# A change to a kernel

A Trainium2 kernel in raw Bass. Each change is traced through the code before it is run; then its result is given, and at the end why.

## The inputs

The reference program's inputs, by name, type and shape:

~~~text
x: float32 [8, 1024, 512]
ctx_1024: float32 [8, 1024, 512]
g_xattn: float32 [1]
g_ffn: float32 [1]
L0_xattn_w_q: float32 [512, 512]
L0_xattn_w_k: float32 [512, 512]
L0_xattn_w_v: float32 [512, 512]
L0_ffn_W1: float32 [2048, 512]
L0_ffn_b1: float32 [2048]
L0_ffn_W2: float32 [512, 2048]
L0_ffn_b2: float32 [512]
~~~

## The kernel

This version passes the check below. Parts that the changes do not touch are left out, as marked.

~~~python
from contextlib import ExitStack
import math
import concourse.bass as bass
from concourse import mybir
ALU = mybir.AluOpType
ACT = mybir.ActivationFunctionType
AX = mybir.AxisListType
F32 = mybir.dt.float32
F16 = mybir.dt.float16
I32 = mybir.dt.int32
P = 128
HI, LO = 0, 1
PASSES = ((HI, HI), (LO, HI), (HI, LO))
def gated_block(nc, x, ctxT, g_xattn, g_ffn, wqT, wkT, wv, w1T, b1c, w2T, b2, out):
    B, _, NQ, DC, QS = ctxT.shape
    S = NQ * QS
    N, D = x.shape
    FC = b1c.shape[1]
    NT = N // P
    TB = S // P
    BODY = 2 * TB
    TURNS = NT // BODY
    GT = 4
    NG = NT // GT
    EPS = 1e-5
    NEG = -3.0e38
    XN = 2.0 ** 10
    YN = 2.0 ** 8
    TOP = 2.0 ** 13
    TOP_V = 2.0 ** 11
    T_DOWN = 2.0 ** -18
    V_DOWN = 2.0 ** -18
    P_UP = 2.0 ** 14
    G_TOP = 2.0 ** 14
    TINY = 2.0 ** -40
# ... lines 36 to 38 left out
    with es:
        def sb(name, shape, dt=F32):
            return es.enter_context(nc.sbuf_tensor(name, shape, dt))
        def ps(name, shape, dt=F32):
            return es.enter_context(nc.psum_tensor(name, shape, dt))
        def sem(name):
            return es.enter_context(nc.semaphore(name))
# ... lines 46 to 48 left out
        ctx_s = sb("ctx_s", [P, 2, 2, DC, S], F16)
        tT = sb("tT", [P, 2, 2, DC, 2 * P], F16)
        v_s = sb("v_s", [P, 2, 2, TB, D], F16)
        xnT = sb("xnT", [P, 2, 2, DC, 2 * P], F16)
        x_ring = sb("x_ring", [P, 8, D])
        xn_both = sb("xn_both", [P, 2, 2, D])
        xn32 = xn_both[:, 0]
        xn_s = xn_both[:, 1].rearrange("p r d -> p (r d)").bitcast(F16).rearrange("p (r a d) -> p r a d", r=2, a=2)
        p32 = sb("p32", [P, S])
        p_s = sb("p_s", [P, 2, 2, S], F16)
        pT = sb("pT", [P, 2, 2, TB, P], F16)
        w1_s = sb("w1_s", [P, DC, FC * P], F16)
        v_work = sb("v_work", [P, 8192], F16)
        vr = sb("vr", [P, 3, D // 2])
        WR = 2
        WCH = 1024
        w_in = sb("w_in", [P, WR, WCH])
        g32 = sb("g32", [P, 2, 4 * P])
        w_neg = g32[:, 1].bitcast(F16)
        b2_row = sb("b2_row", [P, D])
        b1_s = sb("b1_s", [P, FC])
        causal = sb("causal", [P, P])
        ones = sb("ones", [P, P])
        dg = g32[:, 0, 0:2 * P].rearrange("p (w n) -> p w n", w=2)
        ident = g32[:, 0, 2 * P:3 * P]
        bn6 = sb("bn6", [P, 2, 6])
        mv = sb("mv", [P, 2, 2])
        var_s = sb("var_s", [P, 2])
        rstd = sb("rstd", [P, 2])
        minus_half = sb("minus_half", [P, 1])
        negmax = sb("negmax", [P, 2])
        ebias = sb("ebias", [P, 2])
        rowsum = sb("rowsum", [P, 2])
        rinv = sb("rinv", [P, 2])
        osc = sb("osc", [P, 2])
        cmax = sb("cmax", [P, NQ + 1])
        ccol = sb("ccol", [P, 1])
        sc = sb("sc", [P, 40])
        esc = sb("esc", [P, 2])
        fsc = sb("fsc", [P, 2])
        csc = sb("csc", [P, 1])
        wsum = sb("wsum", [P, 16])
        wtot = sb("wtot", [P, 2])
        wqk_in = ctx_s[:, 1, :, :, :].rearrange("p a c s -> p (a c s)").bitcast(F32) \
            .rearrange("p (w c d) -> p w c d", w=2, c=DC)
        prod_in = v_s[:, 1, :, :, :].rearrange("p a t d -> p (a t d)").bitcast(F32) \
            .rearrange("p (w c d) -> p w c d", w=2, c=DC)
        wv32 = prod_in[:, 0]
        raw_q = raw[:, :].rearrange("p (q c s) -> p q c s", q=NQ, c=DC)
        wvt = v_work[:, 0:4096].rearrange("p (a k c n) -> p a k c n", a=2, k=4, c=2)
        ctx_sums = v_work[:, 4096:6144].rearrange("p (a k c n) -> p a k c n", a=2, k=4, c=2)
        sums32 = v_work[:, 6144:8192].bitcast(F32).rearrange("p (k c n) -> p k c n", k=4, c=2)
        wvt32 = prod_in[:, 1].rearrange("p c d -> p (c d)").rearrange("p (k c n) -> p k c n", k=4, c=2)
        w2_s = raw[:, :].bitcast(F16).rearrange("p (f d) -> p f d", d=D)
        x2_in = v_work[:, :].bitcast(F32).rearrange("p (t d) -> p t d", d=D)
        yT = [ctx_s[:, g].rearrange("p a c s -> p (a c s)")[:, 0:14 * 4 * P]
              .rearrange("p (a o c n) -> p a o c n", a=2, o=7, c=2) for g in range(2)]
        v_old = v_s[:, 0].rearrange("p a t d -> p (a t d)")
        g_s = v_old.rearrange("p (r j a n) -> p r j a n", r=2, j=4, a=2)
        g32n = xnT[:, :].rearrange("p r a c n -> p (r a c n)").bitcast(F32).rearrange("p (j n) -> p j n", j=4)
        rr = tT[:, :].rearrange("p r a c n -> p (r a c n)").bitcast(F32).rearrange("p (j n) -> p j n", j=4)
        R1, R2, R3, R5 = range(4)
        v_new = v_s[:, 1].rearrange("p a t d -> p (a t d)")
        rows8 = [flat.bitcast(F32).rearrange("p (o n) -> p o n", o=8)
                 for flat in (v_old[:, 0:4096], pT[:, :].rearrange("p r a j n -> p (r a j n)"), v_new[:, 0:4096],
                              w_in[:, :, :].rearrange("p r n -> p (r n)")[:, 0:2048].bitcast(F16))]
        rows7 = [flat.rearrange("p (a o n) -> p a o n", a=2, o=7)
                 for flat in (v_old[:, 4096:7680], p_s[:, :].rearrange("p r a n -> p (r a n)")[:, 0:3584],
                              v_new[:, 4096:7680],
                              xn_both[:, :, :, :].rearrange("p w r d -> p (w r d)").bitcast(F16)[:, 0:3584])]
        y_out = x_ring[:, 0:4]
        w1v = w1_s[:, :].rearrange("p (d c) (m b n) -> p d c m b n", d=2, c=2, m=FC // 2, b=2)
        wS = [half for t in (wv_s, a_s)
              for half in (t[:, 0].rearrange("p c d -> p (c d)"), t[:, 1].rearrange("p c d -> p (c d)"))]
        wS = [half.rearrange("p (c m n) -> p c m n", c=2, m=FC // 2) for half in wS]
        s_ps = ps("s_ps", [P, S])
        e_ps = ps("e_ps", [P, S])
        v_ps = ps("v_ps", [P, D])
        t_ps = ps("t_ps", [P, 2, 2 * P])
        o_ps = ps("o_ps", [P, D])
        m_ps = ps("m_ps", [P, D])
        a_ps = y_ps = [s_ps[:, 0:D], s_ps[:, D:2 * D], e_ps[:, 0:D], e_ps[:, D:2 * D]]
        vp_a, vp_b, vp_c = e_ps[:, 0:D // 2], v_ps[:, 0:D // 2], e_ps[:, D:D + D // 2]
        vp_b0 = e_ps[:, D + D // 2:2 * D]
        bank_a, bank_b, bank_c = [v_ps[:, :], o_ps[:, :]], m_ps[:, :], t_ps[:, :, :].rearrange("p a n -> p (a n)")
        x_in = [sem(f"x_in{i}") for i in range(8)]
        ctx_in = [sem(f"ctx_in{q}") for q in range(NQ)]
        w_qk_in = [sem(f"w_qk_in{c}") for c in range(DC)]
        w_v_in, small_in, b1_in, b2_in = sem("w_v_in"), sem("small_in"), sem("b1_in"), sem("b2_in")
        consts = sem("consts")
        a_mm, wqk_max, a_bound, a_bound_all = sem("a_mm"), sem("wqk_max"), sem("a_bound"), sem("a_bound_all")
        wmax, w_diag, wmax_all = sem("wmax"), sem("w_diag"), sem("wmax_all")
        link = sem("link")
        wv_scaled, wv_hi, wv_split = sem("wv_scaled"), sem("wv_hi"), sem("wv_split")
        a_scaled, a_hi, a_split = sem("a_scaled"), sem("a_hi"), sem("a_split")
        tanh_done = sem("tanh_done")
        ctx_max, ctx_col, ctx_diag = sem("ctx_max"), sem("ctx_col"), sem("ctx_diag")
        ctx_max_all, ctx_scaled = sem("ctx_max_all"), sem("ctx_scaled")
        ctx_hi, ctx_split = sem("ctx_hi"), sem("ctx_split")
        bn_done, aggr_done, ln_var, ln_rstd = sem("bn_done"), sem("aggr_done"), sem("ln_var"), sem("ln_rstd")
        xn_ready, xn_hi, xn_lo = sem("xn_ready"), sem("xn_hi"), sem("xn_lo")
        x_turned = [sem(f"x_turned{i}") for i in range(2)]
        turn_issued, turn_free = sem("turn_issued"), sem("turn_free")
        wvt_made, wvt_hi, wvt_split = sem("wvt_made"), sem("wvt_hi"), sem("wvt_split")
        sums_made, sums_hi, sums_split = sem("sums_made"), sem("sums_hi"), sem("sums_split")
        vp_mm = [None] + [sem(f"vp{k}_mm") for k in range(1, 8)]
        vr_out, vb_sum, vb_hi, vb_split = sem("vr_out"), sem("vb_sum"), sem("vb_hi"), sem("vb_split")
        t_mm, t_hi, t_split = sem("t_mm"), sem("t_hi"), sem("t_split")
        v_mm, v_hi, v_split = sem("v_mm"), sem("v_hi"), sem("v_split")
        s_mm, s_masked, s_max, s_bias = sem("s_mm"), sem("s_masked"), sem("s_max"), sem("s_bias")
        p_exp, p_hi, p_split = sem("p_exp"), sem("p_hi"), sem("p_split")
        p_turned = [sem(f"p_turned{i}") for i in range(2)]
        p_turn_issued = sem("p_turn_issued")
        pv_mm, o_inv, o_scaled, o_done = sem("pv_mm"), sem("o_inv"), sem("o_scaled"), sem("o_done")
        x2_stored = [sem(f"x2_stored{i}") for i in range(8)]
        w_loaded = [sem(f"w_loaded{i}") for i in range(WR)]
        w_late = [sem(f"w_late{i}") for i in range(3)]
        w_summed, w_total, w_total_all, w_thresh = sem("w_summed"), sem("w_total"), sem("w_total_all"), sem("w_thresh")
        w_negs, w_ternary = sem("w_negs"), sem("w_ternary")
        x2_loaded = [sem(f"x2_loaded{i}") for i in range(12)]
        x2_biased = sem("x2_biased")
        y_bn, y_aggr, y_var, y_rstd, y_rows = sem("y_bn"), sem("y_aggr"), sem("y_var"), sem("y_rstd"), sem("y_rows")
        y_comb, y_hi, y_lo = sem("y_comb"), sem("y_hi"), sem("y_lo")
        y_turned = [sem(f"y_turned{i}") for i in range(2)]
        w1_sums = sem("w1_sums")
        h_mm = [None] + [sem(f"h{k}_mm") for k in range(1, 8)]
        r1_out, r2_out, r3_out, r5_out = sem("r1_out"), sem("r2_out"), sem("r3_out"), sem("r5_out")
        c11_sum, c12_sum, c22_sum, c21_read = sem("c11_sum"), sem("c12_sum"), sem("c22_sum"), sem("c21_read")
        g_act, g_hi, g_split = sem("g_act"), sem("g_hi"), sem("g_split")
        y_mm, y_done = sem("y_mm"), sem("y_done")
        y_stored, X2_ALL = x2_stored[0:4], 16 * (NT // 8 + 1)
        (C_TANH0, C_TANH1, C_G0, C_G1, C_WMAX, C_BMAX, C_MA, C_PA, C_PW, C_PG, C_SA, C_SW, C_SG,
         C_EA, C_FW, C_FG, C_TH1, C_NTH1, C_TH2, C_NTH2, C_CM, C_CP, C_CR, C_ALLA) = range(24)
        def col(c, n=1):
            return sc[:, c:c + n]
        C_ALLW = C_ALLA + 2
        wmx = col(C_ALLW + 2, 2 * DC).rearrange("p (w c) -> p w c", w=2)
        wmp, wbound = col(C_ALLW + 2 + 2 * DC, DC), col(C_ALLW + 2 + 3 * DC)
        MAXES = m_ps[:, 0:2 * P]
        BOUND = m_ps[:, 2 * P:2 * P + 1]
        TOTALS = m_ps[:, P:P + 2]
        WARM = 8
        ctx_batches = ctxT
        LN_LEAD, XT_LEAD, T_LEAD = 5, 4, 2
        FIRST_SLOT = -LN_LEAD
        PLAIN = 2
        NP = (NT - PLAIN * TB) // 2
        SPLIT_AT, PRE_AT, MAIN_AT, LAST_AT = (TB * (PLAIN - 1) + n for n in (4, 5, 6, 7))
        FIRST_SPLITS = {5: (0,), 6: (1, 2), 7: (3,)}
        def pair(t, at):
            u, odd = divmod(t - at, 2)
            return u if not odd and 0 <= u < NP else None
        def ctx_landed(batch, q):
            return 16 * (batch + 1 - q % 2)
        def pair_at(u):
            b, q = PLAIN + u // NQ, u % NQ
            return b, q, b % 2
        def nth_of(u, n):
            return 3 * u + n
        V11, V22, V21 = 1, 2, 3
        B12_DONE, BD_DONE, B21_DONE = 1, 2, 3
        EARLY_MAX = {2: (1, 0), 3: (1, 2)}
        MAX_AT = {2: (1, (1,)), 3: (1, (3,)), 8: (2, (0, 1)), 10: (2, (2,)), 11: (2, (3,))}
        for b in range(PLAIN + 1, B):
            for q, at in enumerate((-3, -1, 1, 3)):
                MAX_AT[TB * (b - 1) + at] = (b, (q,))
        SCALE_AT = {TB * (b - 1) + 4: b for b in range(1, B)}
        W_PLAN = {**{t: "S" for t in range(TB, 2 * TB)}, **{t: "S" for t in range(2 * TB + 1, 3 * TB + 1)},
                  **{t: "T" for t in (29, 30, 32, 37, 38, 40, 45, 46, 53, 54, 55, 56)}}
        TOTAL_SLOTS = {2 * TB: 0, 3 * TB + 1: 1}
        W_LATE = 4
        LATE_UNIT = {0: (0, 1), 1: (2,), 2: (3,)}
        def w_late_at(j):
            return (p32[:, :], p_s[:, 0].rearrange("p a s -> p (a s)").bitcast(F32),
                    p_s[:, 1].rearrange("p a s -> p (a s)").bitcast(F32))[j % 3]
        W_CHUNKS = [(src, dst, k) for src, dst in ((w1T, w1_s), (w2T, w2_s)) for k in range(DC * FC * P // WCH)]
        W_FIRST = NQ * (B - 1 - PLAIN)
        NW = len(W_CHUNKS)
        W_STEPS = []
        for at, kinds in W_PLAN.items():
            for kind in kinds:
                W_STEPS.append((at, kind, sum(k == kind for _, k, _ in W_STEPS)))
        def w_turn(t, kind):
            return [(m, n) for m, (at, k, n) in enumerate(W_STEPS) if at == t and k == kind]
        def w_dst(n):
            _, dst, k = W_CHUNKS[n]
            return dst[:, :, :].rearrange("p a n -> p (a n)")[:, k * WCH:(k + 1) * WCH]
        def w_junk(n):
            return w1_s[:, :].rearrange("p a n -> p (a n)")[:, n % (NW // 2) * WCH:(n % (NW // 2) + 1) * WCH]
        PV0 = 2
        O0 = 1
        def p_turned_by(it, s):
            return it * (BODY // 2) * 32 + (s // 2 + 2) * 32
        def turned_before(it, s):
            return it * BODY * 16 + 16 * ((s + LN_LEAD) - (s + LN_LEAD) % 2)
        NU, UG = NG * 4, 4
        ORDER = (0, 2, 1, 3)
        TILE = (0, 2, 1, 3)
        FIRST_Y = NT - 7
        B22, B11, B21, T1, T2, T3, T4 = range(7)
        def rows_at(q):
            n = 0 if q < 2 else 3 if q == 2 else 1 + q % 2
            return rows8[n], rows7[n]
        def x2_at(g, i):
            return x_ring[:, 4 + i] if g % 3 == 2 else x2_in[:, (i, (6, 4, 7, 5)[i])[g % 3]]
        X2_SPARE = ctx_s[:, 0].rearrange("p a c s -> p (a c s)")[:, 14 * 4 * P:16 * 4 * P].bitcast(F32)
        def x2_first(e):
            g, i = e // GT, TILE[e % GT]
            if g:
                return x2_at(g, i)
            return (X2_SPARE, g32[:, 1], x_ring[:, 0], x_ring[:, 1])[e]
        def rows_step(g):
            return 0 if g == 1 else 4 * g - 5
        EARLY = 6
        ROWS_Q0 = {rows_step(g): g for g in range(2, NG)}
        ROWS_Q1 = {0: 1, **{rows_step(g) + 1: g for g in range(2, NG)}}
        BIAS = {2: 0, 4: 1, **{rows_step(g) + 2: g for g in range(2, NG)}}
        def t_bank(s):
            if s == -1:
                return o_ps[:, :].rearrange("p (a n) -> p a n", a=2)
            if s == 0:
                return e_ps[:, 0:D].rearrange("p (a n) -> p a n", a=2)
            return t_ps[:, :, :]
        def o_bank(last, s):
            return e_ps[:, 0:D] if last and s == BODY else o_ps[:, :]
        def v_diagonal(par, a, q):
            return v_s[:, par, a, 2 * q:2 * q + 2].rearrange("p t (h n) -> p (t h) n", h=2)[:, 0:4:3]
        block = es.enter_context(nc.Block())
        @block.sync
        def _(sp):
            def load_x(tile):
                sp.dma_start(x_ring[:, tile], x_tiles[tile]).then_inc(x_in[tile], 16)
            for c in range(DC):
                sp.dma_start(wqk_in[:, 0, c], wqT[:, c]).then_inc(w_qk_in[c], 16)
                if c == 0:
                    load_x(0)
            for t in range(2, 4):
                load_x(t)
            def load_ctx(batch, q):
                sp.wait_ge(ctx_split, NQ * (batch - 1) + q + 1)
                if batch > PLAIN:
                    sp.wait_ge(sums_made, 4 * (NQ * (batch - 1 - PLAIN) + q + 1))
                sp.dma_start(raw_q[:, q], ctx_batches[batch][:, q]).then_inc(ctx_in[q], 16)
            def load_weights(m):
                if m >= WR:
                    _, kind, n = W_STEPS[m - WR]
                    sp.wait_ge(w_summed if kind == "S" else w_ternary, n + 1)
                src, _, k = W_CHUNKS[W_STEPS[m][2]]
                sp.dma_start(w_in[:, m % WR], src[:, k * WCH:(k + 1) * WCH]).then_inc(w_loaded[m % WR], 16)
            def load_late(j):
                n = NW - W_LATE + j
                if j == 0:
                    sp.wait_ge(p_split, NT)
                elif j < 3:
                    sp.wait_ge(p_turned[0], p_turned_by(0, NT - 2))
                    sp.wait_ge(p_turned[1], p_turned_by(0, NT - 1))
                else:
                    sp.wait_ge(w_ternary, NW - W_LATE + 1)
                src, _, k = W_CHUNKS[n]
                sp.dma_start(w_late_at(j), src[:, k * WCH:(k + 1) * WCH]).then_inc(w_late[j % 3], 16)
            def load_first(e):
                i = TILE[e]
                if e == 1:
                    sp.wait_ge(w_ternary, NW - W_LATE - 1)
                if e >= 2:
                    sp.wait_ge(x2_stored[e - 2], 16 * (NT // 8 + 1))
                sp.dma_start(x2_first(e), out_tiles[i]).then_inc(x2_loaded[i], 16)
            def load_second(i):
                sp.dma_start(x2_at(1, i), out_tiles[GT + i]).then_inc(x2_loaded[GT + i], 16)
            def load_group(g):
                for i in TILE:
                    u = g % 3 * GT + i
                    sp.dma_start(x2_at(g, i), out_tiles[g * GT + i]).then_inc(x2_loaded[u], 16)
            def turn(k, r, dst):
                sp.wait_ge(xn_lo, k + 1)
                sp.sem_inc(turn_issued, 1)
                for a in (HI, LO):
                    sp.dma_start_transpose(dst[:, a], xn_s[:, r, a]).then_inc(x_turned[r], 16)
            def turn_row(it, s, last=False):
                t = it * BODY + s
                k = t + XT_LEAD
                if s + XT_LEAD >= 4:
                    sp.wait_ge(t_mm, k - 2)
                    sp.sem_inc(turn_free, 1)
                pr, q = ((s + XT_LEAD) // 2) % 2, (s + XT_LEAD) % 2
                turn(k, s % 2, xnT[:, pr, :, :, q * P:(q + 1) * P])
            def turn_y(q):
                sp.wait_ge(y_lo, q + 1)
                dst = yT[q // 2 % 2].rearrange("p a o c n -> p (a o c) n")[:, :, q % 2 * P:(q % 2 + 1) * P]
                sp.dma_start_transpose(dst, rows_at(q)[1].rearrange("p a o n -> p (a o n)")).then_inc(y_turned[q % 2], 16)
            def turn_p(it, s):
                r, w = s % 2, s % TB + 1
                sp.wait_ge(p_split, it * BODY + s + 1)
                sp.sem_inc(p_turn_issued, 1)
                sp.wait_ge(pv_mm, it * BODY + s - 1 + PV0)
                sp.sem_inc(p_turn_issued, 1)
                for a in (HI, LO):
                    sp.dma_start_transpose(pT[:, r, a, 0:w], p_s[:, r, a, 0:w * P]).then_inc(p_turned[r], 16)
            def slot(it, s, last=False):
                t = it * BODY + s
                if t > 1 and (not last or t + XT_LEAD < NT):
                    turn_row(it, s, last)
                if not last or t + 6 < NT:
                    sp.wait_ge(x2_stored[(s + 6) % 8], it * (BODY // 8) * 16 + ((s - 2) // 8 + 2) * 16)
                    sp.dma_start(x_ring[:, (s + 6) % 8], x_tiles[t + 6]).then_inc(x_in[(s + 6) % 8], 16)
                u = pair(t, PRE_AT)
                if u is not None and u + NQ < NP:
                    load_ctx(PLAIN + 1 + u // NQ, u % NQ)
                if last and t == NT - 8:
                    sp.wait_ge(s_mm, NT - TB)
# ... lines 359 to 380 left out
                if t == 1:
                    for q in range(NQ):
                        load_ctx(1, q)
                for q in FIRST_SPLITS.get(t - 1, ()):
                    load_ctx(2, q)
            for i in range(8):
# ... lines 387 to 493 left out
            def y_scale(e):
                r = (e + 1) % 2
                pool.wait_ge(y_var, e + 1)
                g.tensor_tensor(rstd[:, r:r + 1], var_s[:, r:r + 1], minus_half[:, :], ALU.pow).then_inc(y_rstd, 1)
# ... lines 498 to 506 left out
            def y_lower(q):
                r8, r7 = rows_at(q)
                pool.wait_ge(y_hi, q + 1)
                g.tensor_tensor(r7[:, LO].rearrange("p o n -> p (o n)"), r8[:, 1:8].rearrange("p o n -> p (o n)"),
                                r7[:, HI].rearrange("p o n -> p (o n)"), ALU.subtract).then_inc(y_lo, 1)
            def add_bias(e):
                x2 = x2_at(e // GT, TILE[e % GT])
                pool.wait_ge(y_rows, e + 1)
                if e == 0:
                    pool.wait_ge(vp_mm[4], NP)
                    pool.wait_ge(w_ternary, NW)
                g.tensor_tensor(x2, x2_first(e), b2_row[:, :], ALU.add).then_inc(x2_biased, 1)
            def last_sum(U):
                pool.wait_ge(r5_out, U + 1)
                pool.wait_ge(r3_out, U + 1)
                g.tensor_tensor(rr[:, R3], rr[:, R3], rr[:, R5], ALU.add).then_inc(c22_sum, 1)
# ... lines 523 to 564 left out
        def _(act):
# ... lines 566 to 572 left out
            def ctx_upper(batch, par, q):
                act.wait_ge(ctx_scaled, batch + 1)
                cols = slice(q * 2 * P, (q + 1) * 2 * P)
                a.activation(ctx_s[:, par, HI, :, cols], raw_q[:, q], ACT.Copy,
                             scale=csc[:, :]).then_inc(ctx_hi, 1)
            def weight_parts_upper():
                act.wait_ge(wvt_made, 4)
                a.activation(wvt[:, HI].rearrange("p k c n -> p (k c n)"), wvt32[:, :].rearrange("p k c n -> p (k c n)"),
                             ACT.Copy, scale=col(C_SW)).then_inc(wvt_hi, 1)
            def ctx_parts_upper(u):
                act.wait_ge(sums_made, 4 * u + 4)
                act.wait_ge(vp_mm[3], u)
                a.activation(ctx_sums[:, HI].rearrange("p k c n -> p (k c n)"),
                             sums32[:, :].rearrange("p k c n -> p (k c n)"), ACT.Copy,
                             scale=csc[:, :]).then_inc(sums_hi, 1)
            def v_first(u):
                act.wait_ge(vp_mm[1], u + 1)
                if u:
                    act.wait_ge(vb_split, nth_of(u - 1, BD_DONE))
                a.activation(vr[:, 0], vp_a, ACT.Copy).then_inc(vr_out, 1)
            def v_second(u):
                act.wait_ge(vp_mm[6], u + 1)
                if u:
                    act.wait_ge(vb_split, nth_of(u - 1, B21_DONE))
                a.activation(vr[:, 2], vp_a, ACT.Copy).then_inc(vr_out, 1)
            def v_third(u):
                act.wait_ge(vp_mm[5], u + 1)
                a.activation(vr[:, 1], vp_a, ACT.Copy).then_inc(vr_out, 1)
            def v12_upper(u):
                _, q, par = pair_at(u)
                act.wait_ge(vp_mm[3], u + 1)
                a.activation(v_s[:, par, HI, 2 * q, D // 2:D], vp_a, ACT.Copy, scale=V_DOWN).then_inc(vb_hi, 1)
            def vd_upper(u):
                _, q, par = pair_at(u)
                act.wait_ge(vb_sum, nth_of(u, V11))
                act.wait_ge(vb_sum, nth_of(u, V22))
                a.activation(v_diagonal(par, HI, q), vr[:, 0:2], ACT.Copy, scale=V_DOWN).then_inc(vb_hi, 1)
            def v21_upper(u):
                _, q, par = pair_at(u)
                act.wait_ge(vb_sum, nth_of(u, V21))
                a.activation(v_s[:, par, HI, 2 * q + 1, 0:D // 2], vr[:, 2], ACT.Copy, scale=V_DOWN).then_inc(vb_hi, 1)
# ... lines 614 to 625 left out
            def sum_weight(m, n):
                act.wait_ge(w_loaded[m % WR], 16 * (m // WR + 1))
                a.activation(w_junk(n), w_in[:, m % WR], ACT.Abs, accum_out=wsum[:, n:n + 1]).then_inc(w_summed, 1)
            def t_upper(it, s):
                pr, h = ((s + T_LEAD) // 2) % 2, s % 2
                act.wait_ge(t_mm, it * BODY + s + T_LEAD + 1)
                a.activation(tT[:, pr, HI, 2 * h:2 * h + 2], t_bank(s), ACT.Copy, scale=T_DOWN).then_inc(t_hi, 1)
            def rows_upper(it, s):
                k = it * BODY + s + LN_LEAD
                r = (s + LN_LEAD) % 2
                act.wait_ge(xn_ready, k + 1)
                if s + LN_LEAD >= 2:
                    act.wait_ge(x_turned[r], turned_before(it, s))
                a.activation(xn_s[:, r, HI], xn32[:, r], ACT.Copy).then_inc(xn_hi, 1)
            def v_upper(it, s):
                j, par = (s + 1) % TB, ((s + 1) // TB) % 2
                act.wait_ge(v_mm, it * BODY + s + 2)
                a.activation(v_s[:, par, HI, j], v_ps[:, :], ACT.Copy, scale=V_DOWN).then_inc(v_hi, 1)
            def slot(it, s, last=False):
# ... lines 645 to 661 left out
                if not last or t + LN_LEAD < NT:
                    rows_upper(it, s)
                for q in FIRST_SPLITS.get(t, ()):
                    ctx_upper(1, 1, q)
                if t == 4:
                    weight_parts_upper()
                if t + 1 < PLAIN * TB:
                    v_upper(it, s)
                if t == 1:
# ... lines 671 to 683 left out
            def unit_copy(U):
                act.wait_ge(h_mm[1], U + 1)
                a.activation(rr[:, R1], bank_a[U % 2], ACT.Copy).then_inc(r1_out, 1)
# ... lines 687 to 698 left out
            def wv_bound():
                act.wait_ge(w_v_in, 16 * DC)
                a.activation(wv_s[:, HI], wv32, ACT.Abs, accum_out=col(C_WMAX)).then_inc(wmax, 1)
            def ctx_bound(h):
                act.wait_ge(ctx_in[2 * h], 16)
                ins = a.activation(ctx_s[:, 0, HI].rearrange("p c s -> p (c s)")[:, h * DC * S // 2:(h + 1) * DC * S // 2],
                                   raw[:, h * DC * S // 2:(h + 1) * DC * S // 2], ACT.Abs, accum_out=cmax[:, h:h + 1])
                if h:
                    ins.then_inc(ctx_max, 1)
# ... lines 708 to 736 left out
            def gelu(U, n, j, half, src):
                f = U % UG * 4 + j
                a.activation(g32n[:, j, half * 2 * P:(half + 1) * 2 * P], src, ACT.Gelu, bias=b1_s[:, f:f + 1],
                             scale=1.0 / YN).then_inc(g_act, 1)
            def upper(U, n, needs):
                j = ORDER[n]
                act.wait_ge(g_act, 8 * U + needs)
                a.activation(g_s[:, U % 2, j, HI], g32n[:, j], ACT.Copy, scale=col(C_SG)).then_inc(g_hi, 1)
            def halves(src, p):
                return src[:, p * 2 * P:(p + 1) * 2 * P]
# ... lines 747 to 791 left out
        def _(dve):
            v = nc.vector
            links = [0]
            def linked(ins):
                links[0] += 1
                ins.then_inc(link, 1)
                dve.wait_ge(link, links[0])
            def power_scale(mx, pw, scale, top):
                linked(v.tensor_scalar(mx, mx, TINY, None, ALU.max))
                linked(v.tensor_scalar(pw.bitcast(I32), mx.bitcast(I32), 0x7F800000, None, ALU.bitwise_and))
                linked(v.reciprocal(scale, pw))
                linked(v.tensor_scalar(scale, scale, top, None, ALU.mult))
            def ctx_lower(batch, par, q):
                dve.wait_ge(ctx_hi, 4 * batch + q + 1)
                cols = slice(q * 2 * P, (q + 1) * 2 * P)
                v.scalar_tensor_tensor(out=ctx_s[:, par, LO, :, cols], in0=raw_q[:, q], scalar=csc[:, :],
                                       in1=ctx_s[:, par, HI, :, cols], op0=ALU.mult,
                                       op1=ALU.subtract).then_inc(ctx_split, 1)
            def weights_max(c):
                dve.wait_ge(w_qk_in[c], 32)
                v.tensor_reduce(wmx[:, :, c], wqk_in[:, :, c], AX.X, ALU.max,
                                apply_absolute_value=True).then_inc(wqk_max, 1)
            def bound_product():
                dve.wait_ge(wqk_max, DC)
                linked(v.tensor_tensor(wmp[:, :], wmx[:, 0], wmx[:, 1], ALU.mult))
                v.tensor_reduce(wbound[:, :], wmp[:, :], AX.X, ALU.add).then_inc(a_bound, 1)
            def scale_product():
                dve.wait_ge(a_bound_all, 1)
                linked(v.tensor_copy(col(C_MA), BOUND))
                power_scale(col(C_MA), col(C_PA), col(C_SA), TOP)
                v.tensor_scalar(col(C_EA), col(C_PA), 1.0 / (XN * T_DOWN * TOP * TOP_V * math.sqrt(D)), None,
                                ALU.mult).then_inc(a_scaled, 1)
            def product_lower():
                for m in range(DC):
                    dve.wait_ge(a_hi, m + 1)
                    v.scalar_tensor_tensor(out=a_s[:, LO, m], in0=a_ps[m], scalar=col(C_SA), in1=a_s[:, HI, m],
                                           op0=ALU.mult, op1=ALU.subtract).then_inc(a_split, 1)
            def wv_max():
                dve.wait_ge(b1_in, 16)
                v.tensor_reduce(col(C_BMAX), b1_s[:, :], AX.X, ALU.max, apply_absolute_value=True).then_inc(wmax, 1)
                dve.wait_ge(wmax, 2)
                for w in range(2):
                    v.tensor_scalar(dg[:, w], ident[:, :], col(C_WMAX + w), None, ALU.mult).then_inc(w_diag, 1)
            def scale_wv():
                dve.wait_ge(wmax_all, 1)
                linked(v.tensor_reduce(col(C_ALLW, 2), MAXES.rearrange("p (w n) -> p w n", w=2), AX.X, ALU.max))
                linked(v.tensor_scalar(col(C_ALLW + 1), col(C_ALLW + 1), float(D), None, ALU.add))
                power_scale(col(C_ALLW, 2), col(C_PW, 2), col(C_SW, 2), TOP_V)
                v.tensor_scalar(col(C_SG), col(C_SG), G_TOP / TOP_V, None, ALU.mult).then_inc(wv_scaled, 1)
            def gates():
                dve.wait_ge(tanh_done, 1)
                linked(v.tensor_scalar(col(C_FW), col(C_PW), col(C_TANH0), 1.0 / (P_UP * V_DOWN * TOP_V * TOP_V),
                                       ALU.mult, ALU.mult))
                linked(v.tensor_scalar(col(C_FG), col(C_PG), col(C_TANH1), 1.0 / G_TOP, ALU.mult, ALU.mult))
                dve.wait_ge(b2_in, 16)
                linked(v.tensor_scalar(b2_row[:, :], b2_row[:, :], col(C_TANH1), None, ALU.mult))
                linked(v.tensor_scalar(fsc[:, 0:1], col(C_FW), col(C_CP), None, ALU.mult))
            def wv_lower():
                dve.wait_ge(wv_hi, 1)
                v.scalar_tensor_tensor(out=wv_s[:, LO], in0=wv32, scalar=col(C_SW), in1=wv_s[:, HI],
                                       op0=ALU.mult, op1=ALU.subtract).then_inc(wv_split, 1)
            def ctx_quarter(batch, q):
                dve.wait_ge(ctx_in[q], ctx_landed(batch, q))
                return v.tensor_reduce(cmax[:, q:q + 1], raw[:, q * DC * QS:(q + 1) * DC * QS], AX.X, ALU.max,
                                       apply_absolute_value=True)
            def weight_parts_lower(h):
                dve.wait_ge(wvt_hi, 1)
                k = slice(2 * h, 2 * h + 2)
                v.scalar_tensor_tensor(out=wvt[:, LO, k].rearrange("p k c n -> p (k c n)"),
                                       in0=wvt32[:, k].rearrange("p k c n -> p (k c n)"), scalar=col(C_SW),
                                       in1=wvt[:, HI, k].rearrange("p k c n -> p (k c n)"), op0=ALU.mult,
                                       op1=ALU.subtract).then_inc(wvt_split, 1)
            def ctx_parts_lower(u):
                dve.wait_ge(sums_hi, u + 1)
                v.scalar_tensor_tensor(out=ctx_sums[:, LO].rearrange("p k c n -> p (k c n)"),
                                       in0=sums32[:, :].rearrange("p k c n -> p (k c n)"), scalar=csc[:, :],
                                       in1=ctx_sums[:, HI].rearrange("p k c n -> p (k c n)"), op0=ALU.mult,
                                       op1=ALU.subtract).then_inc(sums_split, 1)
            def v11(u):
                dve.wait_ge(vp_mm[2], u + 1)
                dve.wait_ge(vr_out, nth_of(u, 1))
                v.tensor_tensor(vr[:, 0], vr[:, 0], vp_b if u else vp_b0, ALU.add).then_inc(vb_sum, 1)
            def v22(u):
                dve.wait_ge(vp_mm[7], u + 1)
                dve.wait_ge(vr_out, nth_of(u, 3))
                v.tensor_tensor(vr[:, 1], vr[:, 1], vp_c, ALU.add).then_inc(vb_sum, 1)
            def v21(u):
                dve.wait_ge(vp_mm[4], u + 1)
                dve.wait_ge(vr_out, nth_of(u, 2))
                v.tensor_tensor(vr[:, 2], vr[:, 2], vp_c, ALU.add).then_inc(vb_sum, 1)
            def v12_lower(u):
                _, q, par = pair_at(u)
                dve.wait_ge(vb_hi, nth_of(u, B12_DONE))
                v.scalar_tensor_tensor(out=v_s[:, par, LO, 2 * q, D // 2:D], in0=vp_a, scalar=V_DOWN,
                                       in1=v_s[:, par, HI, 2 * q, D // 2:D], op0=ALU.mult,
                                       op1=ALU.subtract).then_inc(vb_split, 1)
            def vd_lower(u):
                _, q, par = pair_at(u)
                dve.wait_ge(vb_hi, nth_of(u, BD_DONE))
                v.scalar_tensor_tensor(out=v_diagonal(par, LO, q), in0=vr[:, 0:2], scalar=V_DOWN,
                                       in1=v_diagonal(par, HI, q), op0=ALU.mult,
                                       op1=ALU.subtract).then_inc(vb_split, 1)
            def v21_lower(u):
                _, q, par = pair_at(u)
                dve.wait_ge(vb_hi, nth_of(u, B21_DONE))
                v.scalar_tensor_tensor(out=v_s[:, par, LO, 2 * q + 1, 0:D // 2], in0=vr[:, 2], scalar=V_DOWN,
                                       in1=v_s[:, par, HI, 2 * q + 1, 0:D // 2], op0=ALU.mult,
                                       op1=ALU.subtract).then_inc(vb_split, 1)
            def ctx_diagonal(batch):
                dve.wait_ge(ctx_max, batch + 1)
                v.tensor_reduce(ccol[:, :], cmax[:, :], AX.X, ALU.max).then_inc(ctx_col, 1)
                dve.wait_ge(ctx_col, batch + 1)
                v.tensor_scalar(dg[:, 0], ident[:, :], ccol[:, :], None, ALU.mult).then_inc(ctx_diag, 1)
            def scale_first_ctx():
                dve.wait_ge(ctx_max_all, 1)
                linked(v.tensor_reduce(col(C_CM), MAXES[:, 0:P], AX.X, ALU.max))
                power_scale(col(C_CM), col(C_CP), col(C_CR), TOP_V)
                v.tensor_copy(csc[:, :], col(C_CR)).then_inc(ctx_scaled, 1)
                linked(v.tensor_scalar(esc[:, 0:1], col(C_EA), col(C_CP), None, ALU.mult))
            def ln_variance(k, r):
                v.bn_aggr(mv[:, r], bn6[:, r]).then_inc(aggr_done, 1)
                dve.wait_ge(aggr_done, k + 1)
                v.tensor_scalar(var_s[:, r:r + 1], mv[:, r, 1:2], EPS, XN ** -2, ALU.add, ALU.mult).then_inc(ln_var, 1)
            def ln_rows(k, r, src, free):
                dve.wait_ge(ln_rstd, k + 1)
                if free:
                    dve.wait_ge(xn_lo, k - 1)
                v.tensor_scalar(xn32[:, r], src, mv[:, r, 0:1], rstd[:, r:r + 1], ALU.subtract,
                                ALU.mult).then_inc(xn_ready, 1)
            def ctx_scale(batch, par, nth):
                dve.wait_ge(ctx_max_all, batch + 1)
                def after(ins, n):
                    ins.then_inc(link, 1)
                    dve.wait_ge(link, nth * 4 + links[0] + n)
                after(v.tensor_reduce(col(C_CM), MAXES[:, 0:P], AX.X, ALU.max), 1)
                after(v.tensor_scalar(col(C_CP).bitcast(I32), col(C_CM).bitcast(I32), 0x7F800000, None,
                                      ALU.bitwise_and), 2)
                after(v.reciprocal(col(C_CR), col(C_CP)), 3)
                v.tensor_scalar(esc[:, par:par + 1], col(C_EA), col(C_CP), None, ALU.mult)
                v.tensor_scalar(fsc[:, par:par + 1], col(C_FW), col(C_CP), None, ALU.mult)
                after(v.tensor_scalar(csc[:, :], col(C_CR), TOP_V, None, ALU.mult), 4)
                v.tensor_copy(col(C_CR), csc[:, :]).then_inc(ctx_scaled, 1)
            def t_lower(it, s):
                pr, h = ((s + T_LEAD) // 2) % 2, s % 2
                dve.wait_ge(t_hi, it * BODY + s + T_LEAD + 1)
                v.scalar_tensor_tensor(out=tT[:, pr, LO, 2 * h:2 * h + 2], in0=t_bank(s), scalar=T_DOWN,
                                       in1=tT[:, pr, HI, 2 * h:2 * h + 2], op0=ALU.mult,
                                       op1=ALU.subtract).then_inc(t_split, 1)
            def v_lower(it, s):
                j, par = (s + 1) % TB, ((s + 1) // TB) % 2
                dve.wait_ge(v_hi, it * BODY + s + 2)
                v.scalar_tensor_tensor(out=v_s[:, par, LO, j], in0=v_ps[:, :], scalar=V_DOWN,
                                       in1=v_s[:, par, HI, j], op0=ALU.mult,
                                       op1=ALU.subtract).then_inc(v_split, 1)
            def first_stats(k):
                dve.wait_ge(x_in[k], 16)
                if k >= 2:
                    dve.wait_ge(xn_ready, k - 1)
                v.bn_stats(bn6[:, k % 2], x_ring[:, k]).then_inc(bn_done, 1)
                dve.wait_ge(bn_done, k + 1)
                ln_variance(k, k % 2)
            def first_rows(k):
                ln_rows(k, k % 2, x_ring[:, k], False)
            def slot(it, s, last=False):
                t = it * BODY + s
                live = not last or t < NT
                i, r = s % TB, s % 2
                split, pre, main, tail = pair(t, SPLIT_AT), pair(t, PRE_AT), pair(t, MAIN_AT), pair(t, LAST_AT)
                terns = w_turn(t, "T")
                k, rk = t + LN_LEAD, (s + LN_LEAD) % 2
                norm = not last or k < NT
                y_row = t - FIRST_Y if last and FIRST_Y <= t < FIRST_Y + EARLY else None
                if live:
                    dve.wait_ge(s_mm, t + 1)
                    diag = s_ps[:, i * P:(i + 1) * P]
                    v.tensor_tensor(diag, diag, causal[:, :], ALU.add).then_inc(s_masked, 1)
                    dve.wait_ge(s_masked, t + 1)
                    v.tensor_reduce(negmax[:, r:r + 1], s_ps[:, 0:(i + 1) * P], AX.X, ALU.max,
                                    negate=True).then_inc(s_max, 1)
                    dve.wait_ge(s_max, t + 1)
                    par = (s // TB) % 2
                    v.tensor_scalar(ebias[:, r:r + 1], negmax[:, r:r + 1], esc[:, par:par + 1], None,
                                    ALU.mult).then_inc(s_bias, 1)
                if norm:
                    src = x_ring[:, (s + LN_LEAD) % 8]
                    dve.wait_ge(x_in[(s + LN_LEAD) % 8], it * 2 * 16 + ((s + LN_LEAD) // 8 + 1) * 16)
                    v.bn_stats(bn6[:, rk], src).then_inc(bn_done, 1)
                    dve.wait_ge(bn_done, k + 1)
                    ln_variance(k, rk)
                if pre is not None:
                    ctx_parts_lower(pre)
                if last and t == NT - 1:
                    unit_copy(0)
                    weight_sums(3)
                if live:
                    dve.wait_ge(p_hi, t + 1)
                    v.scalar_tensor_tensor(out=p_s[:, r, LO, 0:(i + 1) * P], in0=p32[:, 0:(i + 1) * P], scalar=P_UP,
                                           in1=p_s[:, r, HI, 0:(i + 1) * P], op0=ALU.mult,
                                           op1=ALU.subtract).then_inc(p_split, 1)
                if not last or t < NT - T_LEAD:
                    t_lower(it, s)
                if tail is not None:
                    v21(tail)
                if norm:
                    ln_rows(k, rk, src, s + LN_LEAD >= 2)
                if tail is not None:
                    v21_lower(tail)
                if pre is not None:
                    v11(pre)
                if main is not None:
                    v22(main)
                    v12_lower(main)
                    vd_lower(main)
                if y_row is not None:
                    y_stats(y_row)
                if t in (5, 6):
                    weight_parts_lower(t - 5)
                if t == 0:
                    gates()
                if t == 1:
                    ctx_lower(0, 0, 2)
                if t in EARLY_MAX:
                    ctx_quarter(*EARLY_MAX[t])
                if t + 1 < PLAIN * TB:
                    v_lower(it, s)
                for m, n in terns:
                    ternary(m, n, w_in[:, m % WR], w_loaded[m % WR], 16 * (m // WR + 1))
                if last and t == NT - 1:
                    unit_first(0)
                if last and t == NT - 2:
                    weight_sums(0)
                    weight_sums(1)
                if last and t == NT:
                    unit_second(0)
                    lower(0, 0)
                if s >= 1:
                    q = (s - 1) % 2
                    v.reciprocal(rinv[:, q:q + 1], rowsum[:, q:q + 1]).then_inc(o_inv, 1)
                    dve.wait_ge(o_inv, t)
                    par = ((s - 1) // TB) % 2
                    v.tensor_scalar(osc[:, q:q + 1], rinv[:, q:q + 1], fsc[:, par:par + 1], None,
                                    ALU.mult).then_inc(o_scaled, 1)
                    dve.wait_ge(o_scaled, t)
                    dve.wait_ge(pv_mm, t + PV0)
                    v.scalar_tensor_tensor(out=x_ring[:, (s - 1) % 8], in0=o_bank(last, s), scalar=osc[:, q:q + 1],
                                           in1=x_ring[:, (s - 1) % 8], op0=ALU.mult, op1=ALU.add).then_inc(o_done, 1)
                if t == 1:
                    ctx_lower(0, 0, 3)
                for q in FIRST_SPLITS.get(t, ()):
                    ctx_lower(1, 1, q)
                if t in MAX_AT:
                    batch, quarters = MAX_AT[t]
                    for q in quarters:
                        ins = ctx_quarter(batch, q)
                    if quarters[-1] == NQ - 1:
                        ins.then_inc(ctx_max, 1)
                        ctx_diagonal(batch)
                if t in SCALE_AT:
                    ctx_scale(SCALE_AT[t], SCALE_AT[t] % 2, SCALE_AT[t] - 1)
                if split is not None:
                    b, q, par = pair_at(split)
                    ctx_lower(b, par, q)
                if last and t == NT - 2:
                    weight_sums(2)
                if y_row is not None:
                    y_normal(y_row)
                if t in TOTAL_SLOTS:
                    w = TOTAL_SLOTS[t]
                    dve.wait_ge(w_summed, (w + 1) * NW // 2)
                    v.tensor_reduce(wtot[:, w:w + 1], wsum[:, w * NW // 2:(w + 1) * NW // 2], AX.X,
                                    ALU.add).then_inc(w_total, 1)
            def weight_sums(n):
                dst, (x0, x1) = wS[n], (((0, 1), (1, 1)), ((1, 0), (0, 0)), ((0, 0), (0, 1)), ((1, 0), (1, 1)))[n]
                if n == 0:
                    dve.wait_ge(w_ternary, NW // 2)
                    dve.wait_ge(vp_mm[3], NP)
                if n == 2:
                    dve.wait_ge(t_mm, NT)
                for c in range(2):
                    if n == 1:
                        dve.wait_ge(w1_sums, c + 1)
                    if n == 3:
                        dve.wait_ge(w1_sums, c + 3)
                    a0 = wS[0][:, c] if n == 1 else w1v[:, x0[0], c, :, x0[1]]
                    a1 = wS[1][:, c] if n == 3 else w1v[:, x1[0], c, :, x1[1]]
                    v.tensor_tensor(dst[:, c], a0, a1, ALU.add if n == 0 else ALU.subtract).then_inc(w1_sums, 1)
            def y_stats(e):
                r, g, i = (e + 1) % 2, e // GT, TILE[e % GT]
                dve.wait_ge(x2_loaded[g % 3 * GT + i], g // 3 * 16 + 16)
                if e >= 2:
                    dve.wait_ge(y_rows, e - 1)
                v.bn_stats(bn6[:, r], x2_first(e)).then_inc(y_bn, 1)
                dve.wait_ge(y_bn, e + 1)
                v.bn_aggr(mv[:, r], bn6[:, r]).then_inc(y_aggr, 1)
                dve.wait_ge(y_aggr, e + 1)
                v.tensor_scalar(var_s[:, r:r + 1], mv[:, r, 1:2], EPS, YN ** -2, ALU.add, ALU.mult).then_inc(y_var, 1)
            def y_normal(e):
                r, q = (e + 1) % 2, e // 2
                slots = (2, 4) if e % 2 == 0 else (0, 2)
                dst = rows_at(e // 2)[0][:, slots[0]:slots[1]].rearrange("p o n -> p (o n)")
                dve.wait_ge(y_rstd, e + 1)
                if q == 1:
                    dve.wait_ge(y_lo, 1)
                if q == 2:
                    dve.wait_ge(w_ternary, NW - W_LATE)
                if q >= 4:
                    dve.wait_ge(y_lo, q - 1)
                v.tensor_scalar(dst, x2_first(e), mv[:, r, 0:1], rstd[:, r:r + 1], ALU.subtract,
                                ALU.mult).then_inc(y_rows, 1)
            def unit_copy(U):
                dve.wait_ge(h_mm[5], U + 1)
                if U:
                    dve.wait_ge(c22_sum, U)
                v.tensor_copy(rr[:, R5], bank_c).then_inc(r5_out, 1)
            def unit_first(U):
                dve.wait_ge(h_mm[2], U + 1)
                dve.wait_ge(r1_out, U + 1)
                v.tensor_tensor(rr[:, R1], rr[:, R1], bank_b, ALU.add).then_inc(c11_sum, 1)
            def unit_second(U):
                dve.wait_ge(h_mm[3], U + 1)
                dve.wait_ge(r2_out, U + 1)
                v.tensor_tensor(rr[:, R2], rr[:, R2], bank_c, ALU.add).then_inc(c12_sum, 1)
            def lower(U, n):
                j = ORDER[n]
                dve.wait_ge(g_hi, 4 * U + n + 1)
                v.scalar_tensor_tensor(out=g_s[:, U % 2, j, LO], in0=g32n[:, j], scalar=col(C_SG),
                                       in1=g_s[:, U % 2, j, HI], op0=ALU.mult, op1=ALU.subtract).then_inc(g_split, 1)
            def y_lower(q):
                r8, r7 = rows_at(q)
                dve.wait_ge(y_hi, q + 1)
                v.tensor_tensor(r7[:, LO].rearrange("p o n -> p (o n)"), r8[:, 1:8].rearrange("p o n -> p (o n)"),
                                r7[:, HI].rearrange("p o n -> p (o n)"), ALU.subtract).then_inc(y_lo, 1)
            def finish_rows(g):
                for i in range(GT):
                    dve.wait_ge(y_mm, g * GT + i + 1)
                    dve.wait_ge(x2_biased, g * GT + GT)
                    dve.wait_ge(y_stored[i], X2_ALL + g * 16)
                    v.scalar_tensor_tensor(out=y_out[:, i], in0=y_ps[i], scalar=col(C_FG),
                                           in1=x2_at(g, i), op0=ALU.mult,
                                           op1=ALU.add).then_inc(y_done, 1)
            def thresholds():
                dve.wait_ge(w_total_all, 2)
                for w, (th, nth) in enumerate(((C_TH1, C_NTH1), (C_TH2, C_NTH2))):
                    v.tensor_scalar(col(th), TOTALS[:, w:w + 1], 0.5 / (D * FC * P), 0.5e-8, ALU.mult,
                                    ALU.max).then_inc(w_thresh, 1)
                    dve.wait_ge(w_thresh, 2 * w + 1)
                    v.tensor_scalar(col(nth), col(th), -1.0, None, ALU.mult).then_inc(w_thresh, 1)
                dve.wait_ge(w_thresh, 4)
            def ternary(m, n, src, loaded, count):
                w = n // (NW // 2)
                th, nth = ((C_TH1, C_NTH1), (C_TH2, C_NTH2))[w]
                if n == 0:
                    thresholds()
                dve.wait_ge(loaded, count)
                if n:
                    dve.wait_ge(w_ternary, n)
                if w:
                    dve.wait_ge(sums_made, 4 * (W_FIRST + (n - NW // 2) // 2 + 1))
                neg = w_neg[:, :]
                if n == NW - W_LATE - 1:
                    neg = w_in[:, (m + 1) % WR].bitcast(F16)[:, 0:WCH]
                if n >= NW - W_LATE:
# ... lines 1154 to 1230 left out
        def _(pe):
            mm = nc.tensor.matmul
            def product(m, cs):
                for c in cs:
                    pe.wait_ge(w_qk_in[c], 32)
                    last_mm = mm(a_ps[m], wqk_in[:, 0, c, m * P:(m + 1) * P], wqk_in[:, 1, c, :],
                                 start=(c == 0), stop=(c == DC - 1))
                return last_mm
# ... lines 1239 to 1270 left out
            def unit_second(U):
                pe.wait_ge(r1_out, U + 1)
                unit_product(U, 6, False)
                if U == 0:
                    pe.wait_ge(w1_sums, 8)
                pe.wait_ge(r5_out, U + 1)
                unit_product(U, 3, False)
            def unit_third(U):
                pe.wait_ge(r2_out, U + 1)
                unit_product(U, 7, False)
            def unit_last(U):
                pe.wait_ge(r3_out, U + 1)
                unit_product(U, 4, False)
# ... lines 1284 to 1300 left out
            def spread_ctx(batch):
                pe.wait_ge(ctx_diag, batch + 1)
                mm(MAXES[:, 0:P], ones[:, :], dg[:, 0], start=True, stop=True).then_inc(ctx_max_all, 1)
            def v_part(u, k):
                b, q, par = pair_at(u)
                def block(i, h):
                    j = 2 * q + i
                    return lambda a, c: ctx_s[:, par, a, 2 * h + c, j * P:(j + 1) * P]
                def part(n):
                    return lambda a, c: ctx_sums[:, a, n, c]
                def weight(h, i):
                    return lambda a, c: wv_s[:, a, 2 * h + c, i * D // 2:(i + 1) * D // 2]
                def weight_part(n):
                    return lambda a, c: wvt[:, a, n, c]
# ... lines 1315 to 1327 left out
            def v_pre(u):
                pe.wait_ge(ctx_split, NQ * PLAIN + u + 1)
                if u:
                    pe.wait_ge(vb_split, nth_of(u - 1, B12_DONE))
                v_part(u, 1)
                if u == 1:
                    pe.wait_ge(v_split, PLAIN * TB)
                if u:
                    pe.wait_ge(vb_sum, nth_of(u - 1, V11))
                v_part(u, 2)
            def v_six(u):
                pe.wait_ge(vr_out, nth_of(u, 1))
                pe.wait_ge(sums_split, u + 1)
                if u == 0:
                    pe.wait_ge(wvt_split, 2)
                v_part(u, 6)
            def v_five(u):
                pe.wait_ge(vr_out, nth_of(u, 2))
                v_part(u, 5)
            def v_seven_three(u):
                pe.wait_ge(vb_sum, nth_of(u - 1, V21) if u else nth_of(u, V11))
                v_part(u, 7)
                pe.wait_ge(vr_out, nth_of(u, 3))
                v_part(u, 3)
            def v_four(u):
                pe.wait_ge(vb_sum, nth_of(u, V22))
                v_part(u, 4)
# ... lines 1355 to 1389 left out
            def slot(it, s, last=False):
# ... lines 1391 to 1427 left out
                if last and t == NT - 1:
                    unit_first(0)
                if t + 1 < PLAIN * TB and t != PRE_AT:
                    v_product(it, s)
                if t - 1 in TOTAL_SLOTS:
# ... lines 1433 to 1435 left out
                if s >= 1:
                    pe.wait_ge(p_turned[(s - 1) % 2], p_turned_by(it, s - 1))
                    if t <= PLAIN * TB:
                        pe.wait_ge(v_split, t)
                    else:
                        u = (t - 1 - PLAIN * TB) // 2
                        pe.wait_ge(vb_split, nth_of(u, B12_DONE))
                        pe.wait_ge(vb_split, nth_of(u, BD_DONE))
# ... lines 1444 to 1493 left out
def kernel(x, ctx_1024, g_xattn, g_ffn, L0_xattn_w_q, L0_xattn_w_k, L0_xattn_w_v, L0_ffn_W1, L0_ffn_b1,
# ... lines 1495 to 1498 left out
    B, S, D = x.shape
    C = D // P
    def chunks(a):
        return np.ascontiguousarray(a.reshape(a.shape[0] // P, P, -1).transpose(1, 0, 2))
# ... lines 1503 to 1517 left out
    args = {n: nc.dram_tensor(f"in_{n}", a.shape, mybir.dt.from_np(a.dtype), kind="ExternalInput").ap()
            for n, a in arrays.items()}
    out = nc.dram_tensor("out_y", (B * S, D), F32, kind="ExternalOutput").ap()
# ... lines 1521 to 1524 left out
~~~

## The check

Each version is built for the chip and then run in the instruction-level simulator with its race detector on. The run must end, and the outputs must be finite and agree with the reference within bounds. A version can fail by a data race, a semaphore race, a deadlock, NaN or inf, wrong values, a read of memory that it has not written, or a refusal by the build. The simulator fills memory that was never written with NaN and refuses most reads of bytes that still belong to an earlier tile.

## Change 1, to the kernel above

~~~diff
--- before.py
+++ after.py
@@ -191,10 +191,10 @@
         ctx_batches = ctxT
         LN_LEAD, XT_LEAD, T_LEAD = 5, 4, 2
         FIRST_SLOT = -LN_LEAD
-        PLAIN = 2
+        PLAIN = 1
         NP = (NT - PLAIN * TB) // 2
         SPLIT_AT, PRE_AT, MAIN_AT, LAST_AT = (TB * (PLAIN - 1) + n for n in (4, 5, 6, 7))
-        FIRST_SPLITS = {5: (0,), 6: (1, 2), 7: (3,)}
+        FIRST_SPLITS = {}
         def pair(t, at):
             u, odd = divmod(t - at, 2)
             return u if not odd and 0 <= u < NP else None
@@ -208,7 +208,7 @@
         V11, V22, V21 = 1, 2, 3
         B12_DONE, BD_DONE, B21_DONE = 1, 2, 3
         EARLY_MAX = {2: (1, 0), 3: (1, 2)}
-        MAX_AT = {2: (1, (1,)), 3: (1, (3,)), 8: (2, (0, 1)), 10: (2, (2,)), 11: (2, (3,))}
+        MAX_AT = {2: (1, (1,)), 3: (1, (3,))}
         for b in range(PLAIN + 1, B):
             for q, at in enumerate((-3, -1, 1, 3)):
                 MAX_AT[TB * (b - 1) + at] = (b, (q,))
~~~

### Trace

1. The hunks in order.
 - `PLAIN` goes from 2 to 1. This moves `NP`, `SPLIT_AT`/`PRE_AT`/`MAIN_AT`/`LAST_AT`, `pair_at`, `W_FIRST`, the `v_upper`/`v_lower`/`v_product` limits, `v_split` counts and the `load_ctx` condition. The buffers touched include `ctx_s`, `v_s`, `vr`, `ctx_sums` and `wvt`, plus the `e_ps`, `v_ps` banks.
 - `FIRST_SPLITS` becomes empty. The early `ctx_upper`/`ctx_lower` calls for batch 1 go, along with the `load_ctx(2, q)` calls hung on the dictionary.
 - `MAX_AT` loses its batch 2 entries at 8, 10 and 11. The loop below it now starts at b = 2.

2. The numbers. `s_ps` is [P, S] and is cut into two D-wide pieces, while the `W_PLAN` keys up to 56 suit S = 1024, D = 512, TB = 8, NT = 64, B = 8. The old NP was (64-16)/2 = 24 with split/pre/main/last at 12, 13, 14, 15. The new NP is (64-8)/2 = 28 with 4, 5, 6, 7. Pair 0 is now b = 1, q = 0, par = 1; the last, u = 27, is b = 7, q = 3.

3. Does batch 2 still get loaded and bounded? SP slot 5 has pair(5, 5) = 0, so `load_ctx(PLAIN + 1 + u // NQ, u % NQ)` loads (2, 0); slots 7, 9 and 11 load the rest. The loop puts maxima at TB*1 + (-3, -1, 1, 3) = 5, 7, 9, 11. `load_ctx(2, 0)` waits `ctx_split` >= 5 and `sums_made` >= 4, the first pair's split and sums. The removed entries therefore have replacements.

4. Is batch 1 split before its scale exists? `SCALE_AT` has 4: 1, and in DVE slot 4 `ctx_scale` precedes `if split is not None`, where pair(4, 4) = 0 gives `ctx_lower(1, 1, 0)`. `ctx_upper` waits `ctx_scaled` >= 2. That order is closed by the printed slot.

5. Do the late ternary waits still fit? `W_FIRST` = 4*(8-1-1) = 24. With NW = 16, n = 15 waits `sums_made` >= 4*(24+3+1) = 112 = 4*28, equal to 4*NP. Pair 24 pre-runs at slot 5+48 = 53, where old pair 20 ran at 13+40 = 53. This adds no new wait cycle.

6. Are the weight parts ready for the first pair? The splits of `wvt` keep fixed slots: `if t == 4: weight_parts_upper()` on ScalarE, and on DVE `if t in (5, 6): weight_parts_lower(t - 5)`. Each lower call increments `wvt_split` once. On PE, `v_six` has `if u == 0: pe.wait_ge(wvt_split, 2)`. So product 6 of pair 0 needs both lower calls, including the one in slot 6. Formerly pair 0 began at slot 13, well after these.

7. DVE slot 5: pre = 0, so `ctx_parts_lower(0)` and then `v11(0)` run. `v11` needs `vp_mm[2]` >= 1 and `vr_out` >= 1, supplied by `v_pre(0)` and `v_first(0)`, neither of which waits for `wvt_split`. Next, `weight_parts_lower(0)` brings `wvt_split` to 1.

8. DVE slot 6: main = pair(6, 6) = 0. The printed order has `v22(main)`, `v12_lower(main)`, `vd_lower(main)`, and only afterwards `if t in (5, 6): weight_parts_lower(t - 5)`. `v22(0)` executes `dve.wait_ge(vr_out, nth_of(u, 3))`, that is `vr_out` >= 3.

9. Could `vr_out` reach 3 without product 6? Its incrementers are `v_first`, `v_second` and `v_third`, one each per pair. `v_second(0)` waits `vp_mm[6]` >= 1. Pair 1 cannot supply a substitute: `v_first(1)` waits `vb_split` >= nth_of(0, BD_DONE) = 2, whose increments come from `v12_lower(0)` and `vd_lower(0)`, behind the blocked `v22`. So `v_second(0)` is required.

10. The body of `v_part` is left out, but `vp_mm[6]` belongs to product 6, which `v_six` issues after its `wvt_split` wait. The cycle is: DVE `v22(0)` waits for `vr_out` 3; ScalarE `v_second(0)` waits for `vp_mm[6]`; PE `v_six(0)` waits for `wvt_split` 2; the second increment sits behind `v22(0)` on the DVE stream. The Trainium skill's PSUM page calls the VectorE queue strict FIFO, and the wait stands in that same stream, so the later call cannot pass it.

11. Might the new early writes race before that? `v_s[:, 1]` aliases `wvt32` in its LO half. `v12_lower(0)` writes block 0 there, while `weight_parts_lower(1)` reads k = 2, 3, which are blocks 4 to 7; `v12_lower(0)` also sits behind the blocked `v22`. The batch 1 upper split reuses the `wqk_in` bytes, and `ctx_upper` waits for `ctx_scaled` >= 2, long after the weight product. PE's `t != PRE_AT` now skips `v_product` at slot 5; any replacement call is left out.

12. Forecast: the certain fault is the cycle in slot 6, present on every schedule and met in the first turn. No printed line shows an earlier race. A deadlock is expected.

Verdict before the run: it deadlocks (chance of passing: 3 in 100).

### Result

The version deadlocked.

~~~text
DeadlockException: Deadlock detected!
simulate(): machine quiescent with 28 timeline(s) still parked — deadlock:
  core 0 I-11281: parked on SemWait { wait: SyncWait { sync_type: semaphore, id: 156, ant_name: Some("wvt_split"), wait_mode: sem_ge_imm, wait_value: Some(2), wait_reg: None }, receive_overhead_ns: 29 }
  core 0 I-1637: parked on SemWait { wait: SyncWait { sync_type: semaphore, id: 145, ant_name: Some("ln_var"), wait_mode: sem_ge_imm, wait_value: Some(12), wait_reg: None }, receive_overhead_ns: 35 }
  core 0 I-205: parked on SemWait { wait: SyncWait { sync_type: semaphore, id: 183, ant_name: Some("p_split"), wait_mode: sem_ge_imm, wait_value: Some(7), wait_reg: None }, receive_overhead_ns: 0 }
  core 0 I-2934: parked on SemWait { wait: SyncWait { sync_type: semaphore, id: 165, ant_name: Some("vp6_mm"), wait_mode: sem_ge_imm, wait_value: Some(1), wait_reg: None }, receive_overhead_ns: 8 }
[cut]
~~~

## Trying a fix

Step 10 finds PE short of `wvt_split` 2 and ScalarE short of `vp6_mm` 1. But `ln_var` 12 and `p_split` 7 belong to DVE slot 6, before `v22`: DVE stalls earlier. Both lower halves must precede slot 5; slot 4 suits. The list is cut.

~~~diff
--- before.py
+++ after.py
@@ -1005,6 +1005,7 @@
                 if y_row is not None:
                     y_stats(y_row)
-                if t in (5, 6):
-                    weight_parts_lower(t - 5)
+                if t == 4:
+                    for h in range(2):
+                        weight_parts_lower(h)
                 if t == 0:
                     gates()
~~~

Both `wvt_split` increments now precede DVE's slot 5. Waiting for `wvt_hi` in slot 4 closes no new cycle: `v_lower` there already needs the `v_hi` that ScalarE issues after `weight_parts_upper`. The count stays 2, and no space is added. The remaining risk is a left-out line with a slot fixed for the old `PLAIN`, such as a PE spread or a Pool sum; the printed lines shift together, so passing is somewhat likelier than not. Chance of passing: 66 in 100.

The patched version passed the check.

The run confirms that both halves in slot 4 end the deadlock; it was not run on a chip. The patch cures the fault and keeps the change, giving up only the later placing of the two calls. "Both lower halves must precede slot 5" is too strong: both calls at the head of slot 5, before its `s_mm` wait, would also precede the stall, since `p_split` had already been raised there.

## Why change 1 failed

The deciding rule comes from the code and the message: an increment that a wait needs must not sit, on its own stream, behind a wait that can be met only once the first wait has passed. With `PLAIN = 2`, pair 0's split began at slot 12, after both halves. A chip would hang too: the Trainium skill's architecture page gives each engine its own instruction stream, and its hang page names unsatisfiable semaphore waits as a cause.

The trace in hindsight. Step 6 decided it: `v_six` needs both halves, one of them in slot 6. Its "slot 13" for the old start is `PRE_AT`; by step 2 the pair's split was already in slot 12.

Step 10 closed the cycle at the wrong wait, and steps 9 and 11 call `v22` blocked. "DVE `v22(0)` waits for `vr_out` 3" was not reached, because `ln_variance` and the `p_split` increment of slot 6 come before it. The order behind `v22` would also block, so the verdict held. Step 12's "the cycle in slot 6" holds only if VectorE's own wait, which the cut list does not show, was one of slot 6, such as `s_mm` 7 at its head.

Step 10 took the content of `v_part` from the semaphore name; the message bears it out. The replacement for `v_product` at slot 5, left open in step 11, remains unseen, but the patched version passed with it.

To carry over. When a constant moves a pipeline's start to earlier slots, list the one-time preparations at fixed slots that the products of its first turn wait for, and check that every increment precedes, on its engine, any wait that can be met only after such a product has been issued.
